# A change to a kernel

A Trainium2 kernel in raw Bass. Each change is traced through the code before it is run; then its result is given, and at the end why.

## The inputs

The reference program's inputs, by name, type and shape:

~~~text
L0_attn_x: float32 [16, 512, 256]
L0_attn_w_q: float32 [256, 256]
L0_attn_w_k: float32 [16, 256]
L0_attn_w_v: float32 [16, 256]
L0_attn_w_out: float32 [256, 256]
L0_attn_softmax_scale: float32 [1]
L0_ffn_W1: float32 [1024, 256]
L0_ffn_b1: float32 [1024]
L0_ffn_W2: float32 [256, 1024]
L0_ffn_b2: float32 [256]
L1_attn_A_log: float32 [128]
L1_attn_B_w: float32 [128, 256]
L1_attn_B_b: float32 [128]
L1_attn_C_w: float32 [256, 128]
L1_attn_C_b: float32 [256]
L1_attn_norm_g: float32 [256]
L1_attn_norm_b: float32 [256]
L1_attn_ff1_w: float32 [128, 384]
L1_attn_ff1_b: float32 [128]
L1_attn_ff2_w: float32 [128, 384]
L1_attn_ff2_b: float32 [128]
L1_attn_ta_w: float32 [128, 384]
L1_attn_ta_b: float32 [128]
L1_attn_tb_w: float32 [128, 384]
L1_attn_tb_b: float32 [128]
L1_attn_out_w: float32 [256, 128]
L1_attn_out_b: float32 [256]
L1_ffn_weight: float32 [256, 256]
L1_ffn_bias: float32 [256]
~~~

## The kernel

This version passes the check below. Parts that the changes do not touch are left out, as marked.

~~~python
from contextlib import ExitStack
import numpy as np
import concourse.bass as bass
from concourse import mybir
ALU = mybir.AluOpType
ACT = mybir.ActivationFunctionType
# ... lines 7 to 12 stand in the diff
GROUP = P // BLOCK_POS
TICKS = 16
SLOTS = 4 * TICKS
STEPS = 8
LN_EPS = 1e-5
FP6_MAX = 7.5
QBLOCK = 32
LEAD = dict(X=3, Q=2, MAX=1, ATTN=0, FFN=-1, SSM=-2, REC=-6, OUT=-7)
BANK_USES = (
    dict(OT="FFN", ATT="FFN", PROJ="FFN", X1T="FFN", FFN1A="FFN", F2_0="FFN"),
    dict(TURND="OUT", LAST="OUT", XT="X", Q="Q", OUT="OUT", TURNX="SSM", B="SSM", NM="MAX", FFN1B="FFN"),
# ... lines 24 to 30 stand in the diff
def block_net(nc, x, w_q, w_k, w_v, w_out, softmax_scale, W1, b1, W2, b2, A_log, B_w, B_b, C_w, C_b,
              norm_g, norm_b, ff1_w, ff1_b, ff2_w, ff2_b, ta_w, ta_b, tb_w, tb_b, out_w, out_b,
              ffn_w, ffn_bias, q_dram, m_dram, x2_dram, out):
    B, S, D = x.shape
    DK = w_k.shape[0]
    H = D // DK
    F = W1.shape[0]
    N = A_log.shape[0]
    NB = S // BLOCK_POS
    R = B // GROUP
    TILES = NB * R
    KT = D // P
    TT = S // P
    FT = F // P
# ... lines 45 to 48 left out
    GW = 3 * B
    assert (KT, TT, R, H, DK, N, STEPS * R) == (2, 4, 4, 16, 16, P, BLOCK_POS)
    FIRST, END = -LEAD["Q"], TILES - LEAD["FFN"]
    REC0, OUT0 = END + LEAD["REC"], END + LEAD["OUT"]
    TAIL_STEPS = STEPS * (TILES - REC0)
    def live(m):
        return 0 <= m < TILES
    def tile_at(table, name, kind, n, at):
        late, slot = divmod(table[name], SLOTS)
        m = n - late + LEAD[kind]
        return m if at == slot and live(m) and (kind not in "XQ" or n - late >= 0) else None
    def times_of_uses(bank):
        times = []
        for order, (name, kind) in enumerate(BANK_USES[bank].items()):
            for m in range(TILES):
                slot = PE_AT[name] + SLOTS * (m - LEAD[kind])
                if kind in "XQ" and m < LEAD[kind]:
                    slot = SLOTS * (m - TILES)
                if slot < SLOTS * END or name == "F2_0":
                    times.append((slot, order, name, m))
        return sorted(times)
    uses = [{(name, m): i for i, (_, _, name, m) in enumerate(times_of_uses(bank))} for bank in range(2)]
    def use(bank, name, m):
        return uses[bank][name, m]
    def mixed_before(j):
        return 3 * min(j, STEPS * REC0) + 2 * max(j - STEPS * REC0, 0)
    def tail_tiles(s, what):
        first = OUT0 if what in ("OUT", "X3R", "LN3", "STATS3", "X3", "X3B", "QMAX", "QSCALE", "QIN", "Q8", "XD", "INPUT") else OUT0 - 1
        return [m for m in range(first, TILES) if s == max(STEPS * (m - OUT0) + TAIL[what], 0)]
# ... lines 78 to 82 left out
    with ExitStack() as ctx:
        def sb(name, shape, dt=F32):
            return ctx.enter_context(nc.sbuf_tensor(name, shape, dt))
        def sem(name):
            return ctx.enter_context(nc.semaphore(name))
# ... lines 88 to 94 left out
        gen_bank = [bank("gen_bank0"), bank("gen_bank1")]
        XK, XR = 4, 6
        ident = sb("ident", [P, P])
        ones = sb("ones", [P, P])
        neg_half = sb("neg_half", [P, 1])
        wqT = sb("wqT", [P, KT, D])
# ... lines 101 to 107 stand in the diff
        gcT = sb("gcT", [P, 3, P])
        ghT = sb("ghT", [P, 3, P])
        owT = sb("owT", [P, D])
        wdT = sb("wdT", [P, KT, D])
        NROW = FT + 1 + 4 + 3 * KT + 1
        rows = sb("rows", [NROW, P])
        cols = sb("cols", [P, NROW])
        C_B1, C_BB, C_G, C_CB, C_NB, C_NG, C_A = 0, FT, FT + 1, FT + 5, FT + 5 + KT, FT + 5 + 2 * KT, FT + 5 + 3 * KT
# ... lines 116 to 125 left out
        gate_ones = sb("gate_ones", [P, STEPS, 3, B])
        gate_of = sb("gate_of", [P, STEPS, 3, B], BF16)
# ... lines 128 to 131 left out
        vaug = sb("vaug", [P, B, TT, 32])
# ... lines 133 to 143 left out
        hT = sb("hT", [P, FT, P])
        csum = sb("csum", [P, R, GROUP, BLOCK_POS])
        go_on = sb("go_on", [P, GROUP, BLOCK_POS])
        states = sb("states", [P, 2, BLOCK_POS, B])
        hseq = sb("hseq", [P, 2, STEPS, B])
# ... lines 149 to 154 left out
        LN1, LN2, LNI, LN3, LN4 = range(5)
# ... lines 156 to 161 left out
        raw_1 = setup_sb("raw_1", [P, FT, D])
# ... lines 163 to 170 left out
        fs = setup_sb("fs", [P, 3, KT * D // QBLOCK])
        xk = setup_sb("xk", [P, XK, TT, D])
        xTk = setup_sb("xTk", [P, 2, KT, S])
        kpiece = setup_sb("kpiece", [P, 3, S], BF16)
# ... lines 175 to 180 stand in the diff
        attT = sb("attT", [P, KT, P])
        x1r = sb("x1r", [P, D])
        x1 = sb("x1", [P, D])
        x1b = sb("x1b", [P, D])
# ... lines 185 to 193 left out
        diff = sb("diff", [P, B])
        total = sb("total", [P, B])
        mixed = sb("mixed", [P, B])
# ... lines 197 to 207 left out
        settled = {e.engine: sem(f"settled{i}") for i, e in enumerate((nc.sync, nc.scalar, nc.vector, nc.gpsimd))}
# ... lines 209 to 250 left out
        emptied = [sem("emptied0"), sem("emptied1")]
# ... lines 252 to 260 left out
        ln_done = [sem(f"ln_done{i}") for i in range(5)]
        x1_hi = sem("x1_hi")
        x1_step = sem("x1_step")
        x1b_ready = sem("x1b_ready")
# ... lines 265 to 270 stand in the diff
        rec_preact = sem("rec_preact")
        tanh_done = sem("tanh_done")
        mix_step = sem("mix_step")
        h_done = sem("h_done")
# ... lines 275 to 286 left out
        for k in range(KT):
            ks = slice(k * P, (k + 1) * P)
# ... lines 289 to 294 left out
        for k in range(KT):
            ks = slice(k * P, (k + 1) * P)
            for m in range(KT):
                turns += [(raw_o[:, m, ks], P, P, woT[:, k, m * P:(m + 1) * P], one, ("o", 0))]
        for k in range(KT):
            ks = slice(k * P, (k + 1) * P)
            turns += [(raw_b[:, ks], P, P, [bwT[:, k, :], (bwgT[:, k, :], cols[:, C_NG + k:C_NG + k + 1])], one, ("b", 0))]
            turns += [(raw_ow[:, k, :], P, P, owT[:, ks], 0.5, ("ow", 0))]
        for f in range(FT):
# ... lines 304 to 313 left out
        for f in range(FT):
            for m in range(KT):
                turns += [(raw_2[:, m, f * P:(f + 1) * P], P, P, w2T[:, f, m * P:(m + 1) * P], one, ("w2", 4))]
        MORE = 3
        group_sizes = (4, 4) + (1, 0, 0, 4, 4, 0, 4, 4, 4, 4, 4, 4, 4, 1, 4, 4, 4, 4, 0)
        assert sum(group_sizes) == len(turns) and len(group_sizes) == 2 + B + MORE and first_turns == 8
# ... lines 320 to 328 left out
        def run_times(eng, tile_time):
# ... lines 330 to 332 left out
            one_block(-1, range(R - LEAD["Q"], R))
            for c in range(NB):
                one_block(c)
            one_block(NB, range(END - TILES))
        @block.sync
        def _(sp):
# ... lines 339 to 343 left out
            def move_queries(m):
# ... lines 345 to 352 left out
                for g, piece in enumerate((0, 0, 0, 1, 1, 2)):
# ... lines 354 to 415 left out
            def tile_time(c, r, n):
                if live(n + LEAD["Q"]) and n >= 0:
                    move_queries(n + LEAD["Q"])
                if live(n + LEAD["REC"]):
# ... lines 420 to 422 left out
                    wait(sp, ln_stats[LN3], 2 * m)
# ... lines 424 to 431 left out
                if live(n + LEAD["OUT"] - 1):
                    m = n + LEAD["OUT"] - 1
                    wait(sp, ln_done[LN4], m + 1)
                    settle(sp)
                    sp.dma_start(out[:, STEPS * m:STEPS * (m + 1), :].rearrange("b s e -> s b e"), x4[:, :]).then_inc(out_stored, 16)
                if n >= 0 and live(n + 4):
                    m = n + 4
                    if m >= XR:
                        sp.wait_ge(emptied[0], use(0, "PROJ", m - XR) + 1)
# ... lines 441 to 444 left out
                if live(n + LEAD["MAX"]):
                    m = n + LEAD["MAX"]
                    sp.wait_ge(emptied[1], use(1, "NM", m) + 1)
# ... lines 448 to 454 left out
            for m in range(OUT0, TILES):
                if m + 1 < TILES:
                    sp.wait_ge(ln_stats[LN3], 2 * (m + 1))
# ... lines 458 to 461 left out
                if m == OUT0:
                    sp.wait_ge(x2s_ready, TILES)
                    settle(sp)
                    sp.dma_start(x2_dram[B - GROUP:B, S - BLOCK_POS:S, :], x2s[:, :]).then_inc(x2s_stored, 16)
                sp.wait_ge(ln_done[LN4], m)
                settle(sp)
                sp.dma_start(out[:, STEPS * (m - 1):STEPS * m, :].rearrange("b s e -> s b e"), x4[:, :]).then_inc(out_stored, 16)
            sp.wait_ge(ln_done[LN4], TILES)
            settle(sp)
            sp.dma_start(out[:, STEPS * (TILES - 1):S, :].rearrange("b s e -> s b e"), x4[:, :]).then_inc(out_stored, 16)
            sp.wait_ge(out_stored, 16 * TILES)
            sp.wait_ge(x2s_stored, 16 * TILES)
        @block.tensor
        def _(pe):
# ... lines 476 to 490 left out
            def turn_x(m):
                wait(pe, emptied[1], use(1, "XT", m))
# ... lines 493 to 499 left out
            def make_queries(m):
                pe.wait_ge(emptied[1], use(1, "Q", m))
                pe.wait_ge(emptied[1], use(1, "XT", m) + 1)
# ... lines 503 to 595 left out
            for pair in range(B + MORE - FIRST_MAX, TICKS // 2):
# ... lines 597 to 639 left out
            def input_bias(m, bank):
                wait(pe, ssm_step, 3 * R * (m // R + 1))
                wait(pe, tanh_done, STEPS * (m - (bank is not gate_bank)))
                pe.matmul(bank[:, 0:STEPS * GW], bias_rows[:, :], gate_of[:, :, :, :].rearrange("a k g b -> a (k g b)"),
                          start=True, stop=False, skip_group_check=True)
            def input_gate(m, bank, g):
                gate = bank[:, 0:STEPS * GW].rearrange("p (k g b) -> p g k b", k=STEPS, g=3)
                pe.matmul(gate[:, g, :, :], gcT[:, g, :],
                          states[:, m // R % 2:m // R % 2 + 1, m % R * STEPS:(m % R + 1) * STEPS, :].rearrange("p a s b -> p (a s) b"),
                          start=False, stop=False, skip_group_check=True)
# ... lines 650 to 653 left out
            def step(m, k, bank):
                wait(pe, h_done, STEPS * m + k)
                prev = hseq[:, m % 2, k - 1, :] if k else hseq[:, (m + 1) % 2, STEPS - 1, :]
                for g in range(3):
                    for q in range(0, P, 32):
                        last = pe.matmul(bank[q:q + 32, k * GW + g * B:k * GW + (g + 1) * B], ghT[:, g, q:q + 32], prev,
# ... lines 660 to 666 stand in the diff
                g0, g1 = gen_bank
                def turn_tile(dst, src):
                    for k in range(KT):
                        last = pe.transpose(dst[:, k * P:(k + 1) * P], src[:, k * P:(k + 1) * P], ident[:, :])
                    return last
                for at in slots:
                    def mine(name, kind):
                        return tile_at(PE_AT, name, kind, n, at)
                    m = mine("INPUT", "REC")
                    if m is not None:
                        input_part(m)
                    for f in range(FT):
                        m = mine(f"F2_{f}", "FFN")
# ... lines 680 to 687 stand in the diff
                    m = mine("TURND", "OUT")
                    if m is not None:
                        pe.wait_ge(emptied[1], use(1, "TURND", m))
                        pe.wait_ge(xd_ready, m + 1)
                        turn_tile(g1, xd).then_inc(filled[1], 1)
                    m = mine("LAST", "OUT")
                    if m is not None:
                        pe.wait_ge(emptied[1], use(1, "LAST", m))
                        pe.wait_ge(emptied[1], use(1, "TURND", m) + 1)
# ... lines 697 to 699 left out
                    m = mine("XT", "X")
                    if m is not None:
                        turn_x(m)
                    m = mine("Q", "Q")
                    if m is not None:
                        make_queries(m)
                    m = mine("OUT", "OUT")
                    if m is not None:
                        pe.wait_ge(emptied[1], use(1, "OUT", m))
                        pe.wait_ge(h_done, STEPS * (m + 1))
                        pe.matmul(g1[:, 0:D], hseq[:, m % 2, :, :], owT[:, :], start=True, stop=True).then_inc(filled[1], 1)
                    m = mine("OT", "FFN")
                    if m is not None:
                        wait(pe, emptied[0], use(0, "OT", m))
# ... lines 714 to 717 left out
                    m = mine("ATT", "FFN")
                    if m is not None:
                        pe.wait_ge(emptied[0], use(0, "ATT", m))
                        turn_tile(g0, att).then_inc(filled[0], 1)
                    m = mine("PROJ", "FFN")
                    if m is not None:
                        pe.wait_ge(emptied[0], use(0, "PROJ", m))
# ... lines 725 to 727 left out
                    m = mine("TURNX", "SSM")
                    if m is not None:
                        pe.wait_ge(emptied[1], use(1, "TURNX", m))
                        pe.wait_ge(ln_done[LNI], m + 1)
                        turn_tile(g1, xn).then_inc(filled[1], 1)
                    m = mine("B", "SSM")
                    if m is not None:
                        pe.wait_ge(emptied[1], use(1, "B", m))
                        pe.wait_ge(emptied[1], use(1, "TURNX", m) + 1)
# ... lines 737 to 739 left out
                    m = mine("X1T", "FFN")
                    if m is not None:
                        pe.wait_ge(emptied[0], use(0, "X1T", m))
                        pe.wait_ge(ln_done[LN1], m + 1)
                        turn_tile(g0, x1).then_inc(filled[0], 1)
                    m = mine("NM", "MAX")
                    if m is not None:
                        wait(pe, emptied[1], use(1, "NM", m))
                        pe.wait_ge(max_taken, TICKS // 2 * (m + 1))
                        pe.transpose(g1[0:16, 0:P], nmax[:, m % 2, :], ident[:, :]).then_inc(filled[1], 1)
                    for half, name in enumerate(("FFN1A", "FFN1B")):
                        m = mine(name, "FFN")
                        if m is not None:
                            pe.wait_ge(emptied[half], use(half, name, m))
                            for piece in range(3):
                                if piece > 0:
                                    pe.wait_ge(x1_step, 2 * m + piece)
                                for f in range(4):
                                    for k in range(KT):
                                        last = pe.matmul(gen_bank[half][:, f * P:(f + 1) * P], w1Tb[:, k, (4 * half + f) * P:(4 * half + f + 1) * P],
                                                         x1piece[:, piece, k, :], start=(piece + f + k == 0), stop=(piece == 2 and k == KT - 1),
                                                         skip_group_check=True)
                            last.then_inc(filled[half], 1)
            run_times(pe, tile_time)
            pe.wait_ge(max_taken, TICKS // 2 * TILES)
            pe.wait_ge(exp_done, TICKS * TILES)
            input_bias(REC0, max_bank[0])
            for g in range(3):
                input_gate(REC0, max_bank[0], g)
            for s in range(TAIL_STEPS + 3 * STEPS):
                i, k = divmod(s, STEPS)
# ... lines 771 to 778 stand in the diff
                    last.then_inc(filled[0], 1)
                if s == TAIL_SSM["TURN"]:
                    pe.wait_ge(emptied[1], len(uses[1]))
                    pe.wait_ge(ln_done[LNI], TILES)
                    for kt in range(KT):
                        last = pe.transpose(gen_bank[1][:, kt * P:(kt + 1) * P], xn[:, kt * P:(kt + 1) * P], ident[:, :])
                    last.then_inc(filled[1], 1)
                if s == TAIL_SSM["B"]:
                    pe.wait_ge(emptied[1], len(uses[1]) + 1)
                    for kt in range(KT):
                        last = pe.matmul(gen_bank[1][:, 0:P], bwgT[:, kt, :], xnT[:, kt, :], start=(kt == 0), stop=(kt == KT - 1))
# ... lines 790 to 801 left out
                for m in tail_tiles(s, "OUT"):
# ... lines 803 to 805 left out
                if REC0 + i + 1 < TILES:
                    part = k - TAIL["INPUT"] if i else 0 if k == STEPS - 1 else -1
# ... lines 808 to 813 left out
        def _(act):
            def copy_turned(i, at, j):
# ... lines 816 to 819 left out
                for d in dsts:
                    d, s = d if isinstance(d, tuple) else (d, scale)
                    by_head = j < first_turns and j % 4 > 1
                    last = act.activation(d, src.rearrange("p (h d) -> p h d", d=DK) if by_head else src, ACT.Copy, scale=s)
# ... lines 824 to 827 left out
            def copy_x(m):
                act.wait_ge(filled[1], use(1, "XT", m) + 1)
                if m > 0:
                    act.wait_ge(filled[1], use(1, "Q", m - 1) + 1)
                act.activation(xTq[:, :, :], gen_bank[1][:, 0:D].rearrange("p (k t) -> p k t", k=KT), ACT.Copy).then_inc(emptied[1], 1)
            def first_piece(m):
                act.wait_ge(filled[1], use(1, "Q", m) + 1)
                wait(act, q_placed, 144 * m)
                act.activation(qpiece[:, 0, :, :], gen_bank[1][:, 0:D].rearrange("p (k t) -> p k t", k=KT), ACT.Copy).then_inc(q_hi, 1)
            def keep_keys(i):
# ... lines 838 to 840 left out
                act.activation(kvT[:, :], score_bank[0][:, :], ACT.Copy).then_inc(kv_kept, 1)
            def keep_values(i):
                act.wait_ge(v_turned, i + 1)
                act.wait_ge(ones_set, 1)
                act.activation(vaug[:, GROUP * i:GROUP * (i + 1), :, :].rearrange("p u t c -> p (u t) c")[:, :, 0:DK],
                               score_bank[1][:, :].rearrange("p (x c) -> p x c", c=2 * DK)[:, :, DK:2 * DK], ACT.Copy).then_inc(v_kept, 1)
            def copy_keys_x(b):
                act.wait_ge(xk_turned, b + 1)
                wait(act, k_made, b - 1)
                for k in range(KT):
                    act.activation(xTk[:, b % 2, k, :], gen_bank[k][:, :], ACT.Copy).then_inc(xk_copied, 1)
            act.dma_start(rows[0:FT, :], b1.rearrange("(r p) -> r p", p=P)).then_inc(loaded["rows"], 16)
            act.dma_start(rows[C_BB:C_BB + 1, :], B_b.rearrange("(r p) -> r p", p=P)).then_inc(loaded["rows"], 16)
            for g, v in enumerate((ff1_b, ff2_b, ta_b, tb_b)):
                act.dma_start(rows[C_G + g:C_G + g + 1, :], v.rearrange("(r p) -> r p", p=P)).then_inc(loaded["rows"], 16)
            act.wait_ge(loaded["scale"], 16)
            def copy_group(i):
                for at, j in enumerate(group(i)):
# ... lines 859 to 871 left out
            for b in range(B + MORE):
                if b + 1 < B:
                    copy_keys_x(b + 1)
                if b < B and b % GROUP == GROUP - 1:
# ... lines 876 to 885 left out
                if b == 15:
                    act.wait_ge(product, 1)
                    act.activation(gcT[:, :, :], gate_bank[:, 0:3 * P].rearrange("p (g n) -> p g n", g=3), ACT.Copy).then_inc(product_out, 1)
                if b == 17:
                    act.wait_ge(bias_turned, 1)
                    act.wait_ge(gate_made, 5)
                    act.activation(bias_rows[0:9, :], gate_bank[0:9, 0:P], ACT.Copy).then_inc(bias_rows_made, 1)
            def tile_time(c, r, n):
                g0, g1 = gen_bank
                def work(slots):
                    for at in slots:
                        def mine(name, kind):
                            return tile_at(ACT_AT, name, kind, n, at)
                        m = mine("OT", "FFN")
                        if m is not None:
                            act.wait_ge(pv_done, TICKS * (m + 1))
                            act.activation(oT[:, :, :], value_bank[:, :].rearrange("p (k t) -> p k t", k=HG), ACT.Copy).then_inc(values_out, 1)
                        m = mine("TURND", "OUT")
                        if m is not None:
                            act.wait_ge(filled[1], use(1, "TURND", m) + 1)
                            act.activation(xdT[:, :, :], g1[:, 0:D].rearrange("p (k t) -> p k t", k=KT), ACT.Copy).then_inc(emptied[1], 1)
                        m = mine("XT", "X")
                        if m is not None:
                            copy_x(m)
                        m = mine("Q", "Q")
                        if m is not None:
                            first_piece(m)
                        m = mine("Q8", "OUT")
                        if m is not None:
# ... lines 915 to 917 left out
                            act.activation(q8[:, :], qin[:, :], ACT.Copy, bias=-2.0 ** -27, saturate=False).then_inc(q8_ready, 1)
                        m = mine("TURNX", "SSM")
                        if m is not None:
                            act.wait_ge(filled[1], use(1, "TURNX", m) + 1)
                            act.activation(xnT[:, :, :], g1[:, 0:D].rearrange("p (k t) -> p k t", k=KT), ACT.Copy).then_inc(emptied[1], 1)
                        m = mine("ATT", "FFN")
                        if m is not None:
                            act.wait_ge(filled[0], use(0, "ATT", m) + 1)
                            act.activation(attT[:, :, :], g0[:, 0:D].rearrange("p (k t) -> p k t", k=KT), ACT.Copy).then_inc(emptied[0], 1)
                        m = mine("X1T", "FFN")
                        if m is not None:
                            act.wait_ge(filled[0], use(0, "X1T", m) + 1)
                            act.activation(x1piece[:, 0, :, :], g0[:, 0:D].rearrange("p (k t) -> p k t", k=KT), ACT.Copy).then_inc(x1_hi, 1)
                        for half, (name, slot) in enumerate((("FFN1A", "GELUA"), ("FFN1B", "GELUB"))):
                            m = mine(slot, "FFN")
                            if m is not None:
                                act.wait_ge(filled[half], use(half, name, m) + 1)
                                for f in range(4):
# ... lines 936 to 941 stand in the diff
                        act.wait_ge(scores_ready, z + 1)
                        wait(act, pv_done, z - 3)
                        act.activation(probs[:, t % 4, :], score_bank[t % 2][:, :], ACT.Exp).then_inc(exp_done, 1)
                    work(range(4 * t, 4 * t + 2))
# ... lines 946 to 952 left out
            for s in range(TAIL_STEPS + 3 * STEPS):
# ... lines 954 to 957 left out
                if s == TAIL_SSM["COPY"]:
                    act.wait_ge(filled[1], len(uses[1]) + 1)
                    act.activation(xnT[:, :, :], gen_bank[1][:, 0:D].rearrange("p (k t) -> p k t", k=KT), ACT.Copy).then_inc(emptied[1], 1)
                for m in tail_tiles(s, "COPY"):
                    act.wait_ge(tail_turn_made, 2 * (m - OUT0 + 1) + 1)
                    act.activation(xdT[:, :, :], score_bank[1][:, 0:D].rearrange("p (k t) -> p k t", k=KT), ACT.Copy).then_inc(tail_turn_taken, 1)
                for m in tail_tiles(s, "Q8"):
# ... lines 965 to 967 left out
                    act.activation(q8[:, :], qin[:, :], ACT.Copy, bias=-2.0 ** -27, saturate=False).then_inc(q8_ready, 1)
        @block.vector
        def _(dve):
# ... lines 971 to 989 left out
            def rest_piece(m):
                dve.wait_ge(q_hi, m + 1)
                dve.tensor_tensor(qrest[:, :, :].rearrange("p k t -> p (k t)"), gen_bank[1][:, 0:D],
                                  qpiece[:, 0, :, :].rearrange("p k t -> p (k t)"), ALU.subtract).then_inc(emptied[1], 1)
# ... lines 994 to 1006 left out
            def setup_part(b):
                if b in (2, 4, 5, 9, 11, 12):
# ... lines 1009 to 1020 left out
                    if part == 2:
                        link(dve.tensor_scalar(tern[:, :], flat, small[:, col + 2:col + 3], None, ALU.is_lt))
                        link(dve.scalar_tensor_tensor(out=flat, in0=flat, scalar=small[:, col + 1:col + 2], in1=tern[:, :],
                                                      op0=ALU.is_gt, op1=ALU.subtract))
# ... lines 1025 to 1067 left out
            def split_keys(i):
# ... lines 1069 to 1073 left out
                dve.tensor_tensor(kres[:, :], kvT[:, :], kpiece[:, 0, :], ALU.subtract).then_inc(k_step, 1)
# ... lines 1075 to 1077 left out
                dve.tensor_tensor(kpiece[:, 2, :], kres[:, :], kpiece[:, 1, :], ALU.subtract).then_inc(k_split, 1)
            for b in range(B + MORE):
# ... lines 1080 to 1088 left out
            for pair in range(B + MORE - FIRST_MAX, TICKS // 2):
# ... lines 1090 to 1096 left out
            def ln_second(i, m, src, dst):
                dve.wait_ge(ln_rstd[i], m + 1)
                dve.tensor_scalar(dst[:, :], src[:, :], meanvar[:, i, 0:1], rstd[:, i:i + 1], ALU.subtract, ALU.mult).then_inc(ln_done[i], 1)
            def normalise_again(m):
                dve.wait_ge(factor_step, 6 * m + 6)
                dve.tensor_scalar(xn[:, :], x2r[:, :], meanvar[:, LN2, 0:1], rstd[:, LNI:LNI + 1], ALU.subtract, ALU.mult).then_inc(ln_done[LNI], 1)
            def mix(j, slot, k):
                dve.wait_ge(tanh_done, j + 1)
                dve.scalar_tensor_tensor(out=diff[:, :], in0=gates[:, 2 * B:3 * B], scalar=1.0, in1=gates[:, 0:B],
                                         op0=ALU.subtract, op1=ALU.mult).then_inc(mix_step, 1)
                dve.scalar_tensor_tensor(out=total[:, :], in0=gates[:, 2 * B:3 * B], scalar=1.0, in1=gates[:, B:2 * B],
                                         op0=ALU.add, op1=ALU.mult).then_inc(mix_step, 1)
                dve.wait_ge(mix_step, mixed_before(j + 1))
                dve.tensor_tensor(hseq[:, slot, k, :], total[:, :], diff[:, :], ALU.subtract).then_inc(h_done, 1)
# ... lines 1111 to 1136 left out
                dve.tensor_scalar(qscale[:, 2, :], qscale[:, 0, :], 64.0, None, ALU.mult).then_inc(quant_step, 1)
                dve.wait_ge(quant_step, at + 5)
            def residual(bank, name, m, dst, add):
                u = use(bank, name, m)
                dve.wait_ge(filled[bank], u + 1)
                dve.tensor_tensor(dst[:, :], gen_bank[bank][:, 0:D], add, ALU.add).then_inc(emptied[bank], 1)
                dve.wait_ge(emptied[bank], u + 1)
            def tile_time(c, r, n):
                g0, g1 = gen_bank
                def work(slots):
                    for at in slots:
                        def mine(name, kind):
                            return tile_at(DVE_AT, name, kind, n, at)
                        m = mine("Q", "Q")
                        if m is not None:
                            rest_piece(m)
                        m = mine("X4R", "OUT")
                        if m is not None:
                            wait(dve, ln_done[LN4], m)
                            dve.wait_ge(x3b_ready, m + 1)
                            residual(1, "LAST", m, x4r, x3b[:, :])
                            ln_first(LN4, m, x4r, None)
                        m = mine("X4", "OUT")
                        if m is not None:
                            wait(dve, out_stored, 16 * m)
                            ln_second(LN4, m, x4r, x4)
                        m = mine("X2R", "SSM")
                        if m is not None:
                            dve.wait_ge(x1b_ready, m + 1)
                            residual(0, "F2_0", m, x2r, x1b[:, :])
                            ln_first(LN2, m, x2r, None)
                        m = mine("OT", "FFN")
                        if m is not None:
                            dve.wait_ge(filled[0], use(0, "OT", m) + 1)
# ... lines 1171 to 1175 left out
                        m = mine("X3R", "OUT")
                        if m is not None:
                            dve.wait_ge(x2f_loaded, 16 * (m + 1))
                            un = use(1, "OUT", m)
# ... lines 1180 to 1183 left out
                            ln_first(LN3, m, x3r, None)
                        m = mine("X3", "OUT")
                        if m is not None:
                            wait(dve, x3b_ready, m)
                            wait(dve, qin_ready, m)
                            ln_second(LN3, m, x3r, x3)
                        m = mine("QUANT", "OUT")
                        if m is not None:
                            dve.wait_ge(ln_done[LN3], m + 1)
# ... lines 1193 to 1195 left out
                        m = mine("X2", "SSM")
                        if m is not None:
                            wait(dve, x2s_ready, m)
                            ln_second(LN2, m, x2r, x2)
                        m = mine("XN", "SSM")
                        if m is not None:
                            if m > 0:
                                dve.wait_ge(filled[1], use(1, "TURNX", m - 1) + 1)
                            normalise_again(m)
                        m = mine("LN1", "FFN")
                        if m is not None:
                            residual(0, "PROJ", m, x1r, xt[:, m % XR, :])
                            ln_first(LN1, m, x1r, None)
                        m = mine("BS", "SSM")
                        if m is not None:
                            dve.wait_ge(filled[1], use(1, "B", m) + 1)
                            add_bias(g1, m // R).then_inc(emptied[1], 1)
                        m = mine("SCAN", "SSM")
                        if m is not None:
                            dve.wait_ge(emptied[1], use(1, "B", m) + 1)
                            scan(m)
                        m = mine("X1", "FFN")
                        if m is not None:
                            wait(dve, x1b_ready, m)
                            ln_second(LN1, m, x1r, x1)
                        m = mine("ORDER", "Q")
                        if m is not None:
                            order_queries(m)
                        m = mine("X1P", "FFN")
                        if m is not None:
                            dve.wait_ge(x1_hi, m + 1)
                            if m > 0:
                                dve.wait_ge(filled[1], use(1, "FFN1B", m - 1) + 1)
                            dve.tensor_tensor(x1rest[:, :, :], g0[:, 0:D].rearrange("p (k t) -> p k t", k=KT), x1piece[:, 0, :, :],
                                              ALU.subtract).then_inc(emptied[0], 1)
                            dve.wait_ge(emptied[0], use(0, "X1T", m) + 1)
                            settle(dve)
# ... lines 1233 to 1238 stand in the diff
                            wait(dve, nm_placed, 32 * m)
                            dve.tensor_copy(nmT[:, 0, :], g1[0:16, 0:P]).then_inc(nm_split, 1)
                            dve.wait_ge(nm_split, m + 1)
                            dve.tensor_tensor(nmT[:, 1, :], g1[0:16, 0:P], nmT[:, 0, :], ALU.subtract).then_inc(emptied[1], 1)
                for t in range(TICKS):
                    u, tt = divmod(t, 4)
                    m = n + 1 if u < 3 else n + 2
                    if live(m) and m > 0 and tt % 2 == 0:
                        take_maxima(m, 2 * ((u + 1) % 4) + tt // 2)
                    work(range(4 * t, 4 * t + 4))
            run_times(dve, tile_time)
            for s in range(TAIL_STEPS + 3 * STEPS):
                i, k = divmod(s, STEPS)
                if s < TAIL_STEPS:
                    mix(STEPS * (REC0 + i) + k, (REC0 + i) % 2, k)
                if s == TAIL_SSM["X2R"]:
                    dve.wait_ge(x1b_ready, TILES)
                    dve.wait_ge(filled[0], len(uses[0]))
                    dve.tensor_tensor(x2r[:, :], gen_bank[0][:, 0:D], x1b[:, :], ALU.add).then_inc(emptied[0], 1)
                    dve.wait_ge(emptied[0], len(uses[0]))
                    ln_first(LN2, TILES - 1, x2r, None)
                if s == TAIL_SSM["X2"]:
                    dve.wait_ge(x2s_ready, TILES - 1)
                    ln_second(LN2, TILES - 1, x2r, x2)
                if s == TAIL_SSM["XN"]:
                    dve.wait_ge(filled[1], use(1, "TURNX", TILES - 2) + 1)
                    normalise_again(TILES - 1)
                if s == TAIL_SSM["BS"]:
                    dve.wait_ge(filled[1], len(uses[1]) + 2)
                    add_bias(gen_bank[1], NB - 1).then_inc(emptied[1], 1)
                if s == TAIL_SSM["SCAN"]:
                    dve.wait_ge(emptied[1], len(uses[1]) + 2)
                    scan(TILES - 1)
                for m in tail_tiles(s, "X4R"):
                    dve.wait_ge(tail_turn_made, 2 * (m - OUT0 + 1) + 2)
                    dve.wait_ge(x3b_ready, m + 1)
                    dve.wait_ge(ln_done[LN4], m)
                    dve.tensor_tensor(x4r[:, :], score_bank[1][:, 0:D], x3b[:, :], ALU.add).then_inc(tail_turn_taken, 1)
                for m in tail_tiles(s, "STATS4"):
                    dve.wait_ge(tail_turn_taken, 2 * (m - OUT0 + 1) + 2)
                    ln_first(LN4, m, x4r, None)
                for m in tail_tiles(s, "X4"):
                    dve.wait_ge(out_stored, 16 * m)
                    ln_second(LN4, m, x4r, x4)
                for m in tail_tiles(s, "X3R"):
# ... lines 1284 to 1287 left out
                for m in tail_tiles(s, "STATS3"):
                    dve.wait_ge(tail_out_taken, m - OUT0 + 1)
                    ln_first(LN3, m, x3r, None)
                for m in tail_tiles(s, "X3"):
                    dve.wait_ge(x3b_ready, m)
                    dve.wait_ge(qin_ready, m)
                    ln_second(LN3, m, x3r, x3)
                for m in tail_tiles(s, "QMAX"):
                    dve.wait_ge(ln_done[LN3], m + 1)
# ... lines 1297 to 1301 left out
        def _(pool):
# ... lines 1303 to 1311 left out
            pool.affine_select(out=gate_ones[:, :, :, :], in_=gate_ones[:, :, :, :], compare_op=ALU.is_ge, fill=0.0, base=0,
                               pattern=[[0, STEPS], [-3, 3], [0, B]], channel_multiplier=1).then_inc(gate_made, 1)
            pool.wait_ge(gate_made, 2)
            pool.affine_select(out=gate_ones[:, :, :, :], in_=gate_ones[:, :, :, :], compare_op=ALU.is_ge, fill=0.0, base=2,
                               pattern=[[0, STEPS], [3, 3], [0, B]], channel_multiplier=-1).then_inc(gate_made, 1)
# ... lines 1317 to 1320 left out
            def more_pieces(m):
                pool.wait_ge(emptied[1], use(1, "Q", m) + 1)
# ... lines 1323 to 1326 left out
                pool.tensor_tensor(qpiece[:, 2, :, :], qrest[:, :, :], qpiece[:, 1, :, :], ALU.subtract).then_inc(q_split, 1)
# ... lines 1328 to 1360 left out
            def outer_factor(m):
                pool.wait_ge(ln_stats[LN2], 2 * m + 2)
# ... lines 1363 to 1365 left out
                pool.tensor_scalar(veps[:, LN2:LN2 + 1], var, LN_EPS, None, ALU.add).then_inc(factor_step, 1)
                pool.wait_ge(factor_step, at + 1)
                pool.tensor_tensor(inv, veps[:, LN2:LN2 + 1], neg_half[:, :], ALU.pow).then_inc(ln_rstd[LN2], 1)
            def inner_factor(m):
                at = 6 * m
                var, inv = meanvar[:, LN2, 1:2], rstd[:, LN2:LN2 + 1]
                pool.wait_ge(ln_rstd[LN2], m + 1)
# ... lines 1373 to 1380 left out
                pool.tensor_tensor(rstd[:, LNI:LNI + 1], square[:, :], inv, ALU.mult).then_inc(factor_step, 1)
            blocks = lambda a: a[:, :].rearrange("p (j i) -> p j i", i=QBLOCK)
            spread = lambda i: qscale[:, i, :].unsqueeze(2).to_broadcast([P, D // QBLOCK, QBLOCK])
            def divide(m):
                pool.wait_ge(ln_done[LN3], m + 1)
# ... lines 1386 to 1388 left out
            def xd_free(m):
                if m > 0 and ("TURND", m - 1) in uses[1]:
                    pool.wait_ge(filled[1], use(1, "TURND", m - 1) + 1)
# ... lines 1392 to 1398 left out
            def residual_store(m):
                pool.wait_ge(ln_done[LN2], m + 1)
                wait(pool, x2s_stored, 16 * m)
                pool.tensor_tensor(x2s[:, :], x2[:, :], ob_row[:, :], ALU.add).then_inc(x2s_ready, 1)
            def last_bias(m):
                wait(pool, ln_stats[LN4], 2 * m)
                pool.wait_ge(ln_done[LN3], m + 1)
                pool.tensor_tensor(x3b[:, :], x3[:, :], fb_row[:, :], ALU.add).then_inc(x3b_ready, 1)
            def tile_time(c, r, n):
                def work(slots):
                    for at in slots:
                        def mine(name, kind):
                            return tile_at(POOL_AT, name, kind, n, at)
# ... lines 1412 to 1442 left out
                        if m is not None:
                            pool.wait_ge(ln_done[LN1], m + 1)
                            wait(pool, ln_stats[LN2], 2 * m)
                            pool.tensor_tensor(x1b[:, :], x1[:, :], b2_row[:, :], ALU.add).then_inc(x1b_ready, 1)
                for t in range(TICKS):
                    work(range(4 * t, 4 * t + 2))
                    m = n + LEAD["REC"]
                    if live(m) and t % 2:
# ... lines 1451 to 1453 left out
                        pool.tensor_tensor(diff[:, :], gates[:, B:2 * B], gates[:, 0:B], ALU.subtract).then_inc(mix_step, 1)
                        pool.tensor_tensor(total[:, :], gates[:, B:2 * B], gates[:, 0:B], ALU.add).then_inc(mix_step, 1)
                        pool.wait_ge(mix_step, 3 * j + 1)
                        pool.tensor_tensor(mixed[:, :], gates[:, 2 * B:3 * B], diff[:, :], ALU.mult).then_inc(mix_step, 1)
# ... lines 1458 to 1467 left out
                for m in tail_tiles(s, "XD"):
                    multiply(m)
                for m in tail_tiles(s, "LN4"):
                    inv_std(LN4, m)
                for m in tail_tiles(s, "LN3"):
                    inv_std(LN3, m)
                for m in tail_tiles(s, "QIN"):
                    divide(m)
                for m in tail_tiles(s, "X3B"):
# ... lines 1477 to 1482 left out
def build(nc, *args):
    B, S, D = args[0].shape
# ... lines 1485 to 1488 left out
def kernel(**inputs):
# ... lines 1490 to 1493 left out
    for name in _INS:
        a = np.ascontiguousarray(inputs[name])
        arrays[f"in_{name}"] = a
        args.append(nc.dram_tensor(f"in_{name}", a.shape, mybir.dt.from_np(a.dtype), kind="ExternalInput").ap())
    args.append(nc.dram_tensor("out_0", arrays["in_L0_attn_x"].shape, F32, kind="ExternalOutput").ap())
# ... lines 1499 to 1501 left out
~~~

## The check

Each version is built for the chip and then run in the instruction-level simulator with its race detector on. The run must end, and the outputs must be finite and agree with the reference within bounds. A version can fail by a data race, a semaphore race, a deadlock, NaN or inf, wrong values, a read of memory that it has not written, or a refusal by the build. The simulator fills memory that was never written with NaN and refuses most reads of bytes that still belong to an earlier tile.

## Change 1, to the kernel above

~~~diff
--- before.py
+++ after.py
@@ -7,6 +7,7 @@
 AX_X = mybir.AxisListType.X
 F32 = mybir.dt.float32
 BF16 = mybir.dt.bfloat16
+F32R = mybir.dt.float32r
 FP8 = mybir.dt.float8e4
 P = 128
 BLOCK_POS = 32
@@ -24,7 +25,7 @@
 )
 PE_AT = dict(XT=22, INPUT=4, Q=0, OUT=27, OT=12, ATT=18, PROJ=29, TURNX=36, B=41, X1T=52, NM=50, FFN1A=56, FFN1B=62, TURND=71, LAST=81, F2_0=63, F2_1=63, F2_2=63, F2_3=63, F2_4=63, F2_5=71, F2_6=71, F2_7=71)
 ACT_AT = dict(XT=21, OT=5, Q=0, ATT=23, Q8=62, TURNX=32, X1T=51, TURND=71, GELUA=59, GELUB=59)
-DVE_AT = dict(Q=2, X2R=8, X3R=28, X2=19, OT=14, X3=56, QUANT=62, XN=26, ORDER=28, LN1=39, X1=46, BS=45, SCAN=60, X1P=51, NM=52, X4R=86, X4=111)
+DVE_AT = dict(Q=2, X2R=8, X3R=28, X2=19, OT=14, X3=56, QUANT=62, XN=26, ORDER=28, LN1=39, X1=46, BS=45, SCAN=60, X1P=51, NM=52, X4R=86, X4=111, HLOA=62, HLOB=65)
 POOL_AT = dict(LN2=6, LN3=53, PIECES=0, X2S=15, QIN=59, XD=63, X3B=54, LN1=38, X1B=60, LN4=97, LNI=15)
 TAIL = dict(OUT=0, X3R=0, LN3=0, STATS3=1, X3=3, X3B=4, QMAX=4, QSCALE=5, QIN=6, Q8=7, XD=8, TURN=9, COPY=9, LAST0=10, LAST1=11, X4R=11, STATS4=12, LN4=12, X4=14, INPUT=1)
 TAIL_SSM = dict(F2=0, X2R=0, LN2=0, X2=2, X2S=2, XN=4, TURN=4, COPY=4, B=5, BS=5, SCAN=6)
@@ -101,7 +102,7 @@
         wkvT = sb("wkvT", [P, KT, 2 * DK])
         woT = sb("woT", [P, KT, D])
         w1Tb = sb("w1Tb", [P, KT, F], BF16)
-        w2T = sb("w2T", [P, FT, D])
+        w2T = sb("w2T", [P, FT, D], F32R)
         bwT = sb("bwT", [P, KT, N])
         bwgT = sb("bwgT", [P, KT, N])
         gxT = sb("gxT", [P, KT, 3, P])
@@ -175,6 +176,8 @@
         kvT = hT[:, FT // 2:FT, :].rearrange("p f t -> p (f t)")
         kres = hT[:, 0:FT // 2, :].rearrange("p f t -> p (f t)")
         setup_memory.close()
+        hhi = sb("hhi", [P, FT, P], F32R)
+        hlo = sb("hlo", [P, FT, P], F32R)
         oT = sb("oT", [P, HG, P])
         rsum = sb("rsum", [P, H])
         att = sb("att", [P, D])
@@ -265,6 +268,8 @@
         x2s_ready = sem("x2s_ready")
         x2s_stored = sem("x2s_stored")
         x2f_loaded = sem("x2f_loaded")
+        h_hi = sem("h_hi")
+        h_lo = sem("h_lo")
         ssm_step = sem("ssm_step")
         factor_step = sem("factor_step")
         go_on_made = sem("go_on_made")
@@ -660,7 +665,8 @@
                                          start=False, stop=True, tile_position=(0, q), skip_group_check=True)
                 last.then_inc(rec_preact, 1)
             def second_layer(f):
-                return pe.matmul(gen_bank[0][:, 0:D], hT[:, f, :], w2T[:, f, :], start=(f == 0), stop=(f == FT - 1), skip_group_check=True)
+                pe.matmul(gen_bank[0][:, 0:D], hhi[:, f, :], w2T[:, f, :], start=(f == 0), stop=False, skip_group_check=True)
+                return pe.matmul(gen_bank[0][:, 0:D], hlo[:, f, :], w2T[:, f, :], start=False, stop=(f == FT - 1), skip_group_check=True)
             def m_lead(u):
                 return 1 if u < 3 else 2
             def general(n, slots):
@@ -680,8 +686,9 @@
                         if m is not None:
                             if f == 0:
                                 wait(pe, emptied[0], use(0, "F2_0", m))
+                                pe.wait_ge(h_lo, 2 * m + 1)
                             if f == FT // 2:
-                                pe.wait_ge(emptied[1], use(1, "FFN1B", m) + 1)
+                                pe.wait_ge(h_lo, 2 * m + 2)
                             last = second_layer(f)
                             if f == FT - 1:
                                 last.then_inc(filled[0], 1)
@@ -771,8 +778,8 @@
                 if s < TAIL_STEPS:
                     step(REC0 + i, k, max_bank[i % 2])
                 if s == TAIL_SSM["F2"]:
-                    pe.wait_ge(emptied[1], use(1, "FFN1B", TILES - 1) + 1)
                     pe.wait_ge(emptied[0], use(0, "F2_0", TILES - 1))
+                    pe.wait_ge(h_lo, 2 * TILES)
                     for f in range(FT):
                         if PE_AT[f"F2_{f}"] >= SLOTS:
                             last = second_layer(f)
@@ -936,6 +943,9 @@
                                     ft = 4 * half + f
                                     last = act.activation(hT[:, ft, :], gen_bank[half][:, f * P:(f + 1) * P], ACT.Gelu, bias=cols[:, C_B1 + ft:C_B1 + ft + 1])
                                 last.then_inc(emptied[half], 1)
+                                act.wait_ge(emptied[half], use(half, name, m) + 1)
+                                rows_of = slice(4 * half, 4 * half + 4)
+                                act.activation(hhi[:, rows_of, :], hT[:, rows_of, :], ACT.Copy).then_inc(h_hi, 1)
                 for t in range(TICKS):
                     z = TICKS * n + t
                     if live(n):
@@ -1233,6 +1243,12 @@
                             dve.tensor_copy(x1piece[:, 1, :, :], x1rest[:, :, :]).then_inc(x1_step, 1)
                             dve.wait_ge(x1_step, 2 * m + 1)
                             dve.tensor_tensor(x1piece[:, 2, :, :], x1rest[:, :, :], x1piece[:, 1, :, :], ALU.subtract).then_inc(x1_step, 1)
+                        for half, name in enumerate(("HLOA", "HLOB")):
+                            m = mine(name, "FFN")
+                            if m is not None:
+                                dve.wait_ge(h_hi, 2 * m + half + 1)
+                                rows_of = slice(4 * half, 4 * half + 4)
+                                dve.tensor_tensor(hlo[:, rows_of, :], hT[:, rows_of, :], hhi[:, rows_of, :], ALU.subtract).then_inc(h_lo, 1)
                         m = mine("NM", "MAX")
                         if m is not None:
                             dve.wait_ge(filled[1], use(1, "NM", m) + 1)
~~~

### Trace

1. The hunks in order.
 - A dtype name `F32R` is added.
 - `DVE_AT` gains `HLOA=62, HLOB=65`. No other slot table changes, and neither do `TAIL` and `TAIL_SSM`.
 - `w2T` [P, FT, D] becomes F32R.
 - `hhi` and `hlo`, [P, FT, P] F32R, are allocated after `setup_memory.close()`.
 - Semaphores `h_hi` and `h_lo` are added.
 - `second_layer(f)` becomes two matmuls into `gen_bank[0]`.
 - In `general`, F2_0 gains a wait for `h_lo` 2m+1. At f == 4 the wait on `emptied[1]` becomes `h_lo` 2m+2.
 - The PE tail swaps its `emptied[1]` wait for `h_lo` 2*TILES.
 - ACT, after each Gelu half, waits on its own `emptied[half]` and copies `hT` to `hhi`, raising `h_hi`.
 - DVE subtracts `hhi` from `hT` into `hlo`, raising `h_lo`.

2. Shapes and operand rules. KT = 2 gives D = 256, and the tables F2_0 to F2_7 give FT = 8. Each of `hhi` and `hlo` takes 8*128*4 = 4096 bytes per partition, 8 KiB together. The full SBUF total cannot be formed, because many allocations are left out. Both new tiles and `w2T` are F32R, so each matmul has matching operands in SBUF and an output of 256 fp32 columns, half a PSUM bank. The new ACT and DVE instructions touch SBUF only. `w2T` is written by the setup copies of `turns` with scale `one`, under its own name. The Trainium skill does not say which rules a float32r producer must meet. Nothing printed here is refused.

3. Accumulation. f == 0 starts with the `hhi` matmul, `start=True`; the `hlo` matmul has `start=False`; the stop stands on the `hlo` matmul of f == 7. One group stays open in `gen_bank[0]`, as before, and no second start clears its bits. `second_layer` returns the later matmul, so `filled[0]` rises after both. The skill's TensorE page says matmuls complete in program order, so that increment covers all sixteen. This closes.

4. Is the `hT` read on ACT ordered after the Gelu writes? The fourth Gelu carries `last.then_inc(emptied[half], 1)`, and `act.wait_ge(emptied[half], use(half, name, m) + 1)` follows. ACT's queue is strict FIFO by the skill. Could another increment meet the wait? The next fill of that bank waits for that same value on PE, so no later use can contribute. This closes.

5. Can ACT overwrite `hT` or `hhi` of tile m while DVE or PE still reads it? Gelu of tile m+1 waits for `filled[0]` of FFN1A(m+1), PE slot 56. PE issues that after F2_0 to F2_7 of tile m (slots 63 and 71 of the earlier count, 71 being slot 7 of the next n). F2_0 waited for `h_lo` 2m+1 and F2_4 for 2m+2, so both DVE subtractions of m are complete. The matmuls of m precede FFN1A(m+1) in completion order. DVE's next write of `hlo` waits for `h_hi`, hence for the same chain. This closes where these waits can be met.

6. Counts of `h_hi`. GELUA and GELUB both stand at 59, and the loop takes half 0 before half 1. Tile 0 raises 1 then 2, tile 1 raises 3 then 4. DVE waits for `2 * m + half + 1`: 1, 2, 3, 4. Only ACT raises it. This closes.

7. Where does DVE run its two halves? `tile_at` does `late, slot = divmod(table[name], SLOTS)` with SLOTS = 64, and `m = n - late + LEAD[kind]`, with LEAD["FFN"] = -1.
 - HLOA = 62: late 0, slot 62, m = n - 1. Tile 0 runs at n = 1.
 - HLOB = 65: late 1, slot 1, m = n - 2. Tile 0 runs at n = 2.
 - A middle tile 10: HLOA at n = 11, HLOB at n = 12, slot 1. `h_lo` reads 21 then 22.
 PE's F2_4 = 63: late 0, slot 63, m = n - 1. For tile 0 it stands at n = 1, one DVE iteration before the subtraction it waits for.

8. Does that crossing already block at tile 0? PE at slot 63 of n = 1 waits for `h_lo` 2. DVE must pass slots 62, 63 and 64, and at t = 0 of n = 2 it first runs `take_maxima(3, 2)`. That call needs scores from PE. Whether PE emits them before or after slot 63 of n = 1 lies in lines left out, so a cycle there is possible but not shown.

9. What about the last tile? `END = TILES - LEAD["FFN"]` = TILES + 1. `run_times` ends with `one_block(NB, range(END - TILES))`, that is range(1), so the last n is NB*R = TILES. With B/GROUP = R = 4 and S/32 = 16 blocks, TILES = 64 and the last n is 64.
 - HLOA at n = 64, slot 62: m = 63. It runs, and `h_lo` becomes 127.
 - HLOB at n = 64, slot 1: m = 62. That is the increment to 126, before HLOA of 63.
 - HLOB of tile 63 would need n = 65, which no `tile_time` call reaches.

10. Does the DVE tail make up for it? PE's tail does so for its own late work: `if PE_AT[f"F2_{f}"] >= SLOTS` reissues F2_5 to F2_7. The DVE tail starts with `mix(...)`, then X2R, X2, XN, BS, SCAN and the `tail_tiles` work. The diff adds no hunk there. `h_lo` is a new name, and its only `.then_inc(h_lo, 1)` is the line inside `work`. Unchanged left-out lines cannot use a name that did not exist. The final value of `h_lo` is 64 + 63 = 127.

11. Who waits for 128? At n = 64, slot 63, `mine("F2_4", "FFN")` gives m = 63, and PE meets `pe.wait_ge(h_lo, 2 * m + 2)` = 128. F2_0 passed with 127. PE stops at F2_4. The tail's `pe.wait_ge(h_lo, 2 * TILES)` asks for the same 128. With PE stopped, `filled[0]` of F2_0(63) never comes. DVE's tail X2R waits on `filled[0]` for `len(uses[0])`, and SP never reaches 16*TILES on `out_stored`. The suspicion in step 9 ends in a hang.

12. The setup overlap: `hhi` and `hlo` sit where setup buffers were released. Their first writes come at n = 1, slot 59 and later, behind FFN1A and a long chain through PE. The left-out setup lines hold the exact readers; nothing printed shows an open access.

13. Weighing. The missing HLOB of tile 63 is certain on every schedule: 127 increments against a wait for 128. The crossing in step 8 would, if real, be the same kind of failure earlier. No race or wrong value stands out before it, and a refusal over space or float32r rests on nothing printed. The forecast is a deadlock.

Verdict before the run: it deadlocks (chance of passing: 3 in 100).

### Result

The version deadlocked.

~~~text
DeadlockException: Deadlock detected!
simulate(): machine quiescent with 22 timeline(s) still parked — deadlock:
  core 0 I-2190: parked on SemWait { wait: SyncWait { sync_type: semaphore, id: 172, ant_name: Some("ln_stats3"), wait_mode: sem_ge_imm, wait_value: Some(118), wait_reg: None }, receive_overhead_ns: 0 }
  core 0 I-25757: parked on SemWait { wait: SyncWait { sync_type: semaphore, id: 196, ant_name: Some("h_lo"), wait_mode: sem_ge_imm, wait_value: Some(128), wait_reg: None }, receive_overhead_ns: 29 }
  core 0 I-32775: parked on SemWait { wait: SyncWait { sync_type: semaphore, id: 200, ant_name: Some("rec_preact"), wait_mode: sem_ge_imm, wait_value: Some(473), wait_reg: None }, receive_overhead_ns: 8 }
[cut]
~~~

## Trying a fix

Steps 9 to 11 found this fault: I-25757 waits for `h_lo` 128, while `HLOB=65` leaves 127. `ln_stats3` 118 is 2*59, SP's first tail wait; `rec_preact` 473 is 8*59+1, past the loop. The final half belongs directly after DVE's loop, leaving the earlier order alone.

~~~diff
--- before.py
+++ after.py
@@ -1264,4 +1264,6 @@
                     work(range(4 * t, 4 * t + 4))
             run_times(dve, tile_time)
+            dve.wait_ge(h_hi, 2 * TILES)
+            dve.tensor_tensor(hlo[:, FT // 2:FT, :], hT[:, FT // 2:FT, :], hhi[:, FT // 2:FT, :], ALU.subtract).then_inc(h_lo, 1)
             for s in range(TAIL_STEPS + 3 * STEPS):
                 i, k = divmod(s, STEPS)
~~~

The added subtraction is the 128th increment, after HLOA of tile 63, so it releases F2_4 and the tail. Its wait needs only ACT's last `hhi` copy, which ACT makes in the final iteration before any tail step. The order of all earlier work is the one that ran up to the hang, and no memory is added. A race reported only at the end, or values outside the bounds after the float32r rounding, remain possible. Chance of passing: 88 in 100.

The patched version passed the check.

The run confirms that one further HLOB after DVE's loop lets the program end, free of reported races and within the bounds; the patched version was not run on a chip. It cures the fault: the missing subtraction is really done, and no wait is loosened or part of the change given up. The printed code shows no second place to mend, but the added half is unconditional, so it would count twice if `HLOB` moved below `SLOTS`.

## Why change 1 failed

The deciding rule comes from the kernel's own code: DVE work of kind FFN at slot `SLOTS` or later needs a tail copy for the last tile. Before the change F2_4 waited for `emptied[1]`, raised by ACT's Gelu at slot 59, below `SLOTS`, so the last tile's increment came inside the loop. PE's own late matmuls, F2_5 to F2_7, had their tail copy. A chip would hang too: the increment is absent from the program.

The trace in hindsight. Steps 9 to 11 decided it, and they hold. Step 8's open doubt is settled for this schedule: PE was parked at the last tile's wait, so those of tiles 0 to 62 were all met, and the patched version keeps that crossing and passes. The left-out order of score work had kept it open. Step 2's space and float32r doubts are settled only for the check, as the program was built and simulated. Step 12 rested on left-out setup lines; the patched version raised no complaint there.

To carry over. When a change adds or moves software-pipelined work, compute the last tile's iteration from the slot and from the lead of its kind. If the loop ends before that iteration, check that the engine's tail issues the work, then compare the total increments with the largest wait.
